# A change to a kernel

A Trainium2 kernel in raw Bass. Each change is traced through the code before it is run; then its result is given, and at the end why.

## The inputs

From the reference program:

~~~python
kernel_name = 'mk_adaln_d1_jaxref_r4_9c84b6'
~~~

The reference program's inputs, by name, type and shape:

~~~text
L0_attn_X: float32 [4, 512, 512]
L0_attn_W_in: float32 [1536, 512]
L0_attn_b_in: float32 [1536]
L0_attn_W_out: float32 [512, 512]
L0_attn_b_out: float32 [512]
L0_ffn_gate_w: float32 [64, 512]
L0_ffn_gu_w: float32 [64, 256, 512]
L0_ffn_dp_w: float32 [64, 512, 128]
L0_ffn_sh_gate_w: float32 [128, 512]
L0_ffn_sh_up_w: float32 [128, 512]
L0_ffn_sh_down_w: float32 [512, 128]
L0_ffn_sh_gate1_w: float32 [1, 512]
L0_c: float32 [4, 512]
L0_wmod: float32 [512, 3072]
~~~

## The kernel

This version passes the check below. Parts that the changes do not touch are left out, as marked.

~~~python
from contextlib import ExitStack
import numpy as np
import concourse.bass as bass
from concourse import mybir
ALU = mybir.AluOpType
ACT = mybir.ActivationFunctionType
F32 = mybir.dt.float32
BF16 = mybir.dt.bfloat16
I32 = mybir.dt.int32
U32 = mybir.dt.uint32
P = 128
BATCH = 4
SEQ = 512
D = 512
KC = D // P
TPB = SEQ // P
TOKENS = BATCH * SEQ
TILES = TOKENS // P
# ... lines 19 to 21 left out
TOPK = 8
INNER = 128
EV = EXPERTS + 1
GU = 2 * INNER
WROW = KC * GU + D
WSLOTS = 4
SLOT_COLS = TOKENS // P
PAD_ID = TOKENS
ROWS = TOKENS + P
EXPERT_TILES = TOKENS * TOPK // P + EXPERTS
PLAN = EXPERT_TILES + 8
ROUND = 8
AHEAD = 5
YBUFS = 4
# ... lines 36 to 47 stand in the diff
    def mark(self, ins):
        ins.then_inc(self.sem, 1)
        self.n += 1
        return self.start + self.n
def build(nc, x_in, w_in, b_col, b_row, w_out, b_out, gates, experts, c_t, w_mod, tables, rope_rows,
# ... lines 53 to 59 stand in the diff
        def sb(name, shape, dt=F32):
            return ctx.enter_context(nc.sbuf_tensor(name, shape, dt))
        def sem(name):
            return ctx.enter_context(nc.semaphore(name))
        x = sb("x", [P, TILES * D])
        front = sb("front", [P, KC * NMOD * D])
        region = [front[:, i * KC * D:(i + 1) * KC * D] for i in range(NMOD)]
        wmod = [region[i].rearrange("p (k d) -> p k d", k=KC) for i in (0, 3, 4, 1, 2, 5)]
        hT = region[0].rearrange("p (k s) -> p k s", k=KC)
# ... lines 69 to 78 left out
        wqkv = sb("wqkv", [P, KC * 3 * D])
        win = wqkv[:, :].rearrange("p (k e) -> p k e", k=KC)
# ... lines 81 to 91 left out
        rows_g = sb("rows_g", [P, BATCH, D])
        gate_w = sb("gate_w", [P, KC, EV])
        const = sb("const", [P, CONSTS])
        ident = const[:, C_ID:C_ID + P]
# ... lines 96 to 98 left out
        tbl = sb("tbl", [P, DUMMY_COL + 1, 2], I32)
# ... lines 100 to 119 left out
        topv = sb("topv", [P, TPB, TOPK])
        topi = sb("topi", [P, TPB, TOPK], U32)
        topif = sb("topif", [P, TPB, TOPK])
# ... lines 123 to 126 left out
        etop = sb("etop", [P, TPB, TOPK])
# ... lines 128 to 131 left out
        gate_sh = sb("gate_sh", [P, TILES])
        rank_all = sb("rank_all", [P, TPB, EV])
        pick = region[5][:, 0:D].rearrange("p (k e) -> p k e", k=TOPK)
        rank_f = sb("rank_f", [P, TPB, TOPK])
        rank_i = sb("rank_i", [P, TPB, TOPK], I32)
        idx_i = sb("idx_i", [P, TPB, TOPK], I32)
        place_r = sb("place_r", [P, TPB, TOPK], I32)
        place_q = sb("place_q", [P, TPB, TOPK], I32)
        place_e = sb("place_e", [P, TPB, TOPK], I32)
        place = [sb(f"place{i}", [P, TPB, TOPK], I32) for i in range(2)]
        pay = [sb(f"pay{i}", [P, TPB, TOPK, 2], I32) for i in range(2)]
        zrow = sb("zrow", [P, D])
# ... lines 144 to 150 left out
        plan_f = sb("plan_f", [1, 2, PLAN])
        plan = sb("plan", [1, 2, PLAN], I32)
        cum_i = sb("cum_i", [1, EV], I32)
        rounds_f = sb("rounds_f", [1, 1])
        rounds_i = sb("rounds_i", [1, 1], I32)
        xg = [a[:, i, :] for a in (xn, h2) for i in range(TPB)]
        gid = sb("gid", [P, ROUND], I32)
        sid = sb("sid", [P, ROUND], I32)
        wgt = sb("wgt", [P, ROUND])
# ... lines 160 to 169 stand in the diff
        mod_t = [shared_w[0:BATCH, i * D:(i + 1) * D] for i in range(3)]
        bank = [ctx.enter_context(nc.psum_tensor(f"bank{i}", [P, 512], F32)) for i in range(8)]
        mod_bank = [bank[m][0:BATCH, :] for m in (0, 1, 4, 6, 7, 0)]
        s_const = sem("s_const")
        s_small = sem("s_small")
        s_wmod = [sem(f"s_wmod{i}") for i in range(NMOD)]
        s_x0 = sem("s_x0")
        s_x1 = sem("s_x1")
        s_xrest = sem("s_xrest")
# ... lines 179 to 185 left out
        s_zero = sem("s_zero")
# ... lines 187 to 189 left out
        s_tbl = [sem(f"s_tbl{i}") for i in range(4)]
        s_fill = sem("s_fill")
# ... lines 192 to 244 left out
        s_rk = sem("s_rk")
        s_rd = sem("s_rd")
        s_pay = sem("s_pay")
        s_place = sem("s_place")
        s_cnt = sem("s_cnt")
        s_ntile = sem("s_ntile")
        s_cum = sem("s_cum")
        s_past = sem("s_past")
        s_flat = sem("s_flat")
# ... lines 254 to 260 stand in the diff
        s_T = sem("s_T")
        s_xT = sem("s_xT")
        s_G = sem("s_G")
        s_sl = sem("s_sl")
        s_in = sem("s_in")
        s_I = sem("s_I")
# ... lines 267 to 275 stand in the diff
        x_view = x_in.rearrange("(b i p) d -> b p i d", i=TPB, p=P)
# ... lines 277 to 283 stand in the diff
            return mod_rows[b, m * D:(m + 1) * D].unsqueeze(0).to_broadcast([P, D])
        def apart(eng):
            eng.nop(nofuse=True)
        def finish_h2(eng, b):
            eng.wait_ge(s_rows_b, 32 * (b + 1))
            eng.wait_ge(s_tpC, KC * (b + 1))
            for i in range(TPB):
                eng.tensor_tensor(h2[:, i, :], h2[:, i, :], rows_b[:, 0, :], ALU.mult).then_inc(s_h2m, 1)
                eng.wait_ge(s_h2m, TPB * b + i + 1)
                eng.tensor_tensor(h2[:, i, :], h2[:, i, :], rows_b[:, 1, :], ALU.add).then_inc(s_h2, 1)
        def rounds_used(eng):
            return eng.value_load(rounds_i[0:1, 0:1], min_val=0, max_val=ROUNDS - 1) + 1
        block = ctx.enter_context(nc.Block())
        @block.sync
        def _(sp):
            sp.dma_start(cT[:, :], c_t).then_inc(s_small, 16)
            sp.dma_start(bqc[:, :], b_col).then_inc(s_small, 16)
            sp.dma_start(bout_r, b_out.to_broadcast([BATCH, D])).then_inc(s_small, 16)
# ... lines 302 to 304 left out
            sp.dma_start(x_tiles[:, 0:TPB, :], x_view[0]).then_inc(s_x0, 16)
            load_wmod(1)
            sp.dma_start(const[:, :], tables).then_inc(s_const, 16)
            load_wmod(2)
            sp.dma_start(win[:, :, D:3 * D], w_in[:, :, D:3 * D]).then_inc(s_win[1], 16)
            sp.dma_start(bias_kv[:, :, :], b_row.unsqueeze(0).to_broadcast([P, 2, D])).then_inc(s_att, 16)
# ... lines 311 to 323 left out
            def store_rows(half):
                sp.wait_ge(s_modr, half + 1)
                sp.dma_start(mod_rows[:, :].rearrange("b (m d) -> b m d", m=NMOD)[:, 3 * half:3 * half + 3, :],
# ... lines 327 to 330 left out
            sp.dma_start(x_tiles[:, TPB:2 * TPB, :], x_view[1]).then_inc(s_x1, 16)
            for m in range(3, NMOD):
                load_wmod(m)
            for b in range(2, BATCH):
                sp.dma_start(x_tiles[:, b * TPB:(b + 1) * TPB, :], x_view[b]).then_inc(s_xrest, 16)
            store_rows(1)
            load_rows_b(0)
            for b in range(BATCH):
                sp.dma_start(rows_g[:, b, :], mod_row(5, b)).then_inc(s_rows_g, 16)
            sp.dma_start(shared_w[:, :], experts[0]).then_inc(s_shw, 16)
# ... lines 341 to 349 stand in the diff
                load_rows_a(b)
            next_rows_a(1)
            for b in range(BATCH):
                if b + 2 < BATCH:
                    next_rows_a(b + 2)
                sp.wait_ge(s_h2, TPB * (b + 1))
                sp.dma_start(h2_view[b], h2[:, :, :]).then_inc(s_h2w, 16)
                if b + 1 < BATCH:
                    load_rows_b(b + 1)
            def load_w(e):
                slot = (e & (WSLOTS - 1)) * WROW
                sp.dma_start(wqkv[:, bass.ds(slot, WROW)], experts[bass.ds(e, 1)].rearrange("o p w -> (o p) w")).then_inc(s_w, 16)
# ... lines 362 to 365 left out
            for done in s_scat:
                sp.wait_ge(done, 16 * TOPK * TILES // 2)
            for i in range(4):
                n = EXPERTS * SLOT_COLS // 4
                sp.dma_start(tbl[:, SLOT_COLS + i * n:SLOT_COLS + (i + 1) * n, :],
                             slots[:, :].rearrange("(p c) w -> p c w", p=P)[:, i * n:(i + 1) * n, :]).then_inc(s_tbl[i], 16)
            sp.wait_ge(s_plan, 2)
            with sp.Fori(WSLOTS + 1, EV) as e:
                done = sp.value_load(cum_i[0:1, bass.ds(e - WSLOTS, 1)], min_val=1, max_val=EXPERT_TILES)
                sp.wait_ge(s_d, done)
                apart(sp)
                sp.wait_ge(s_w, 16 * e - 16)
                apart(sp)
# ... lines 379 to 402 stand in the diff
                for i in range(TPB):
                    g = x_at(b * TPB + i)
                    pool.wait_ge(s_rows_a, 48 * (b + 1))
                    pool.wait_ge(s_xn, TPB * b + i + 1)
                    if i:
                        pool.wait_ge(s_res, TPB * b + i)
                    elif b:
                        pool.wait_ge(s_res, TPB * b)
                    apart(pool)
                    a = t.mark(pool.tensor_tensor(pool_t, xn[:, i, :], rows_a[:, 1, :], ALU.mult))
                    c = t.mark(pool.tensor_tensor(g, g, rows_a[:, 2, :], ALU.add))
                    pool.wait_ge(s_pres, c)
                    apart(pool)
                    pool.tensor_tensor(g, g, pool_t, ALU.add).then_inc(s_res, 1)
            def scatter(b):
                for i in range(TPB):
                    pool.wait_ge(s_place, 2 * (b + 1 + (i if b == BATCH - 1 else 0)))
                    for k in range(TOPK):
                        pool.indirect_dma_start(
                            out=slots[:, :], out_offset=bass.IndirectOffsetOnAxis(ap=place[b % 2][:, i, k:k + 1], axis=0),
                            in_=pay[b % 2][:, i, k, :], in_offset=None).then_inc(s_scat[b % 2], 16)
# ... lines 424 to 428 left out
            scatter(0)
            finish_h2(pool, 1)
            residual(3)
            scatter(1)
            finish_h2(pool, 2)
            scatter(2)
            scatter(3)
            pool.wait_ge(s_tbl[0], 16)
# ... lines 437 to 445 stand in the diff
                apart(pool)
# ... lines 447 to 474 stand in the diff
                with pool.If(r < used):
# ... lines 476 to 484 stand in the diff
            sc.activation(silu_c[:, :], cT[:, :], ACT.Silu).then_inc(s_silu, 1)
            def take_root(b, n):
                sc.wait_ge(s_var[n], b + 1)
                sc.activation(root[:, n, :], var[:, n, :], ACT.Sqrt).then_inc(s_root[n], 1)
            def norm1(b):
                take_root(b, 0)
                sc.wait_ge(s_mv, b + 1)
                if b:
                    sc.wait_ge(s_tpA, KC * b)
                    sc.wait_ge(s_res, TPB * b)
                for i in range(TPB):
                    sc.activation(xn[:, i, :], x_at(b * TPB + i), ACT.Identity, bias=shift[:, i:i + 1],
                                  scale=rstd[:, i:i + 1]).then_inc(s_xn, 1)
            def turned_h(b):
# ... lines 499 to 501 left out
                for c in range(KC):
                    sc.wait_ge(s_tpA, KC * b + c + 1)
                    at = c * BATCH + b
                    sc.activation(hT[:, c, :], bank[c % 2][:, :], ACT.Identity, bias=firstc[:, at:at + 1],
                                  scale=firstc[:, KC * BATCH + at:KC * BATCH + at + 1]).then_inc(s_hT, 1)
# ... lines 507 to 524 left out
            def norm2(b):
# ... lines 526 to 529 left out
                for i in range(TPB):
                    sc.activation(h2[:, i, :], x_at(b * TPB + i), ACT.Identity, bias=shift2[:, i:i + 1],
                                  scale=rstd2[:, i:i + 1]).then_inc(s_xn2, 1)
            def turned_h2(b):
                if b:
                    sc.wait_ge(s_shg, b)
                for c in range(KC):
                    sc.wait_ge(s_tpC, KC * b + c + 1)
                    at = c * BATCH + b
                    sc.activation(h2T[:, c, :], bank[c % 2][:, :], ACT.Identity, scale=secondc[:, at:at + 1],
                                  bias=secondc[:, KC * BATCH + at:KC * BATCH + at + 1]).then_inc(s_h2T, 1)
# ... lines 541 to 576 left out
                if b != BATCH - 2:
                    shared_silu(b)
            def take_x(t, s):
                sc.wait_ge(s_T, t + 1)
                if not (isinstance(t, int) and t < 4):
                    sc.wait_ge(s_G, t - 3)
                sc.activation(h2T[:, s % 4, :], bank[s % 2][:, :], ACT.Copy).then_inc(s_xT, 1)
            def silu(t, s):
                sc.wait_ge(s_G, t + 1)
# ... lines 586 to 598 stand in the diff
                    round_act(r)
        @block.vector
        def _(ve):
            def step(t, ins):
                ve.wait_ge(t.sem, t.mark(ins))
            t0 = Tally(s_v)
            ve.memset(ones_bf[:, :], 1.0).then_inc(s_cst, 1)
            ve.memset(ones1[:, :], 1.0).then_inc(s_cst, 1)
            ve.memset(mask[:, :, 0:1], 1.0).then_inc(s_cst, 1)
            ve.memset(seen[:, TPB, :], 0.0).then_inc(s_cst, 1)
            def one_over_root(t, n, to):
                step(t, ve.reciprocal(to, root[:, n, :]))
                step(t, ve.tensor_tensor(corr[:, n, :], to, to, ALU.mult))
                step(t, ve.tensor_tensor(corr[:, n, :], corr[:, n, :], var[:, n, :], ALU.mult))
                step(t, ve.tensor_scalar(corr[:, n, :], corr[:, n, :], -0.5, 1.5, ALU.mult, ALU.add))
            def stats1(b):
                t = Tally(s_vl, (2 * TPB + 5) * b)
# ... lines 616 to 618 left out
                for i in range(TPB):
                    a = t.mark(ve.bn_stats(stats[:, i, :], x_at(b * TPB + i)))
# ... lines 621 to 625 left out
                ve.tensor_scalar(var[:, 0, :], mean_var[:, :, 1], LN_EPS, None, ALU.add).then_inc(s_var[0], 1)
                ve.wait_ge(s_root[0], b + 1)
                one_over_root(t, 0, rstd[:, :])
                step(t, ve.tensor_tensor(rstd[:, :], rstd[:, :], corr[:, 0, :], ALU.mult))
                ve.scalar_tensor_tensor(out=shift[:, :], in0=mean_var[:, :, 0], scalar=-1.0, in1=rstd[:, :],
                                        op0=ALU.mult, op1=ALU.mult).then_inc(s_mv, 1)
# ... lines 632 to 634 left out
            ve.tensor_copy(tri_bf[:, :], const[:, C_TRI:C_TRI + P]).then_inc(s_cst, 1)
            ve.wait_ge(s_mod, 2)
            t0.mark(ve.tensor_copy(first[0], mod_bank[0]))
            step(t0, ve.tensor_scalar(first[1], mod_bank[1], 1.0, None, ALU.add))
# ... lines 639 to 641 left out
            def away_from_zero(m, to):
                g = mod_bank[m]
                ve.wait_ge(s_mod, m + 1)
                t0.mark(ve.tensor_scalar(mod_t[0], g, 0.0, 2.0, ALU.is_ge, ALU.mult))
                step(t0, ve.tensor_scalar(mod_t[2], g, -1.0, 0.25, ALU.mult, ALU.max))
                step(t0, ve.tensor_tensor(mod_t[1], g, mod_t[2], ALU.max))
                step(t0, ve.tensor_scalar(mod_t[2], mod_t[0], -1.0, None, ALU.add))
                step(t0, ve.tensor_tensor(to, mod_t[2], mod_t[1], ALU.mult))
            away_from_zero(2, modr[0][:, 0, :])
            step(t0, ve.tensor_tensor(mod_t[0], bout_r, first[0], ALU.add))
            t0.mark(ve.tensor_tensor(modr[0][:, 1, :], modr[0][:, 0, :], first[1], ALU.mult))
            step(t0, ve.tensor_tensor(modr[0][:, 2, :], modr[0][:, 0, :], mod_t[0], ALU.mult))
# ... lines 654 to 656 left out
            def keys_values(b):
                t = Tally(s_va, VA * b)
                for i in range(TPB):
# ... lines 660 to 663 left out
                    t.mark(ve.tensor_tensor(kb, bank[2][:, :], bias_kv[:, 0, :], ALU.add))
                    ve.wait_ge(s_va, t.start + t.n)
                    ve.nop().then_inc(s_kvr, 1)
                    t.mark(ve.tensor_tensor(rope_t[:, 0:HALF], kb[:, HALF:ROT], ksin[:, i, 0:HALF], ALU.mult))
                    c = t.mark(ve.tensor_tensor(rope_t[:, HALF:ROT], kb[:, 0:HALF], ksin[:, i, HALF:ROT], ALU.mult))
                    ve.wait_ge(s_va, c)
                    step(t, ve.tensor_tensor(kb[:, 0:ROT], kb[:, 0:ROT], kcos[:, i, :], ALU.mult))
                    step(t, ve.tensor_tensor(kb[:, 0:ROT], kb[:, 0:ROT], rope_t[:, 0:ROT], ALU.add))
                    ve.nop().then_inc(s_kro, 1)
                    ve.wait_ge(s_kv, 2 * TPB * b + 2 * i + 2)
                    step(t, ve.tensor_tensor(vb, bank[3][:, :], bias_kv[:, 1, :], ALU.add))
# ... lines 675 to 677 left out
                    ve.tensor_tensor(kv[:, i, :], kb, vb, ALU.mult).then_inc(s_kvp, 1)
# ... lines 679 to 685 left out
                ve.tensor_tensor(krn[:, :], krn[:, :], corr[:, 2, :], ALU.mult).then_inc(s_rn, 1)
                assert t.n == VA, t.n
            def rope_queries(b):
                t = Tally(s_vq, VQ * b)
# ... lines 690 to 692 left out
                t.mark(ve.tensor_tensor(rope_q[0], qT[:, 1, :], qsin[:, :], ALU.mult))
                c = t.mark(ve.tensor_tensor(rope_q[1], qT[:, 0, :], qsin[:, :], ALU.mult))
                ve.wait_ge(s_vq, c)
                t.mark(ve.tensor_tensor(qT[:, 0, :], qT[:, 0, :], qcos[:, :], ALU.mult))
                c = t.mark(ve.tensor_tensor(qT[:, 1, :], qT[:, 1, :], qcos[:, :], ALU.mult))
                ve.wait_ge(s_vq, c)
                ve.tensor_tensor(qT[:, 0, :], qT[:, 0, :], rope_q[0], ALU.subtract).then_inc(s_qro, 1)
                ve.tensor_tensor(qT[:, 1, :], qT[:, 1, :], rope_q[1], ALU.add).then_inc(s_qro, 1)
                assert t.n == VQ - 1, t.n
            def weigh_w_out(b):
                t = Tally(s_vq, VQ * b + VQ - 1)
# ... lines 704 to 710 left out
                for k in range(KC):
                    ve.scalar_tensor_tensor(out=woa[:, k, :], in0=wo[:, k, :], scalar=asum[:, k:k + 1],
                                            in1=rows_a[:, 0, :], op0=ALU.mult, op1=ALU.mult).then_inc(s_woa, 1)
            VD = 1 + TPB * TOPK + 6
            def read_ranks(b):
                t = Tally(s_vd, VD * b)
                if b >= 2:
                    ve.wait_ge(s_scat[b % 2], 16 * TOPK * TPB * (b // 2))
# ... lines 719 to 722 left out
            def pick_ranks(t, i):
                for k in range(TOPK):
                    c = t.mark(ve.scalar_tensor_tensor(
                        out=pick[:, k, :], in0=const[:, C_IOTA:C_IOTA + EXPERTS], scalar=topif[:, i, k:k + 1],
                        in1=rank_all[:, i, 1:EV], op0=ALU.is_equal, op1=ALU.mult,
                        accum_out=rank_f[:, i, k:k + 1]))
                ve.wait_ge(s_vd, c)
            def make_pairs(t, b, i=None):
                at, n = (slice(None), TPB) if i is None else (slice(i, i + 1), 1)
                if i is None or i == 0:
                    t.mark(ve.reciprocal(rsum[:, :], esum[:, :]))
                step(t, ve.tensor_copy(rank_i[:, at, :], rank_f[:, at, :]))
                t.mark(ve.tensor_scalar(place_r[:, at, :], rank_i[:, at, :], P - 1, 10, ALU.bitwise_and, ALU.logical_shift_left))
                t.mark(ve.tensor_scalar(place_q[:, at, :], rank_i[:, at, :], 7, None, ALU.logical_shift_right))
# ... lines 737 to 744 stand in the diff
                                 rsum[:, at].unsqueeze(2).to_broadcast([P, n, TOPK]), ALU.mult).then_inc(s_place, 1)
                assert t.n == VD or i is not None, t.n
            VB = 3 * TPB + 5
            def add_x(b):
                t = Tally(s_vb, VB * b)
                early = b and b < BATCH - 1
                if early:
                    find = read_ranks(b - 1)
                    pick_ranks(find, 0)
# ... lines 754 to 756 left out
                for i in range(TPB):
                    g = x_at(b * TPB + i)
# ... lines 759 to 764 left out
                    step(t, ve.tensor_tensor(g, bank[4 + i % 2][:, :], g, ALU.add))
# ... lines 766 to 769 left out
                ve.tensor_scalar(var[:, 1, :], mean_var2[:, :, 1], LN_EPS, None, ALU.add).then_inc(s_var[1], 1)
                ve.wait_ge(s_root[1], b + 1)
                one_over_root(t, 1, rstd2[:, :])
                step(t, ve.tensor_tensor(rstd2[:, :], rstd2[:, :], corr[:, 1, :], ALU.mult))
                ve.scalar_tensor_tensor(out=shift2[:, :], in0=mean_var2[:, :, 0], scalar=-1.0,
                                        in1=rstd2[:, :], op0=ALU.mult, op1=ALU.mult).then_inc(s_mv2, 1)
                assert t.n == VB
            VC = 2 + 4 * TPB + 4
            def choose(b):
                t = Tally(s_vc, VC * b)
# ... lines 780 to 789 left out
                ve.tensor_scalar(ntop[:, :], topv[:, :, 0], -1.0, None, ALU.mult).then_inc(s_top, 1)
# ... lines 791 to 794 left out
                for i in range(TPB):
                    step(t, ve.tensor_tensor(seen[:, i + 1, :], seen[:, i, :], mask[:, i, :], ALU.add))
# ... lines 797 to 803 left out
                step(t, ve.tensor_scalar(sh1[:, :], esh[:, :], 1.0, None, ALU.add))
                ve.reciprocal(gate_sh[:, b * TPB:(b + 1) * TPB], sh1[:, :]).then_inc(s_gate, 1)
                assert t.n == VC, t.n
            def shared_inner(b):
# ... lines 808 to 810 left out
                ve.tensor_tensor(shared_inter[:, :], bank[3][:, :], shared_act[:, :], ALU.mult).then_inc(s_shi, 1)
            def shared_sum(b, tiles=range(TPB)):
                ve.wait_ge(s_rows_g, 16 * BATCH)
                for i in tiles:
                    g = b * TPB + i
                    ve.wait_ge(s_shd, g + 1)
                    if g:
                        ve.wait_ge(s_shx, g)
                    ve.scalar_tensor_tensor(out=shared_out, in0=bank[2 + i % 2][:, :], scalar=gate_sh[:, g:g + 1],
                                            in1=rows_g[:, b, :], op0=ALU.mult, op1=ALU.mult).then_inc(s_sht, 1)
                    ve.wait_ge(s_sht, g + 1)
                    ve.tensor_tensor(x_at(g), x_at(g), shared_out, ALU.add).then_inc(s_shx, 1)
# ... lines 823 to 827 left out
            t0.mark(ve.tensor_scalar(modr[1][:, 0, :], mod_bank[4], 1.0, None, ALU.add))
# ... lines 829 to 837 left out
            for b in range(BATCH):
# ... lines 839 to 845 left out
                if b == BATCH - 2:
                    shared_sum(b - 1, range(0, 2))
                    choose(b)
                    shared_sum(b - 1, range(2, TPB))
                elif b and b < BATCH - 1:
                    shared_sum(b - 1)
# ... lines 852 to 865 left out
                if b == BATCH - 1:
                    finish_h2(ve, b)
                    shared_sum(b - 1)
# ... lines 869 to 872 left out
            step(t0, ve.tensor_scalar(count_f[:, :], count_i[:, :], float(P - 1), None, ALU.add))
            step(t0, ve.tensor_copy(count_i[:, :], count_f[:, :]))
            step(t0, ve.tensor_scalar(tiles_i[:, :], count_i[:, :], 7, None, ALU.logical_shift_right))
# ... lines 876 to 878 left out
            step(t0, ve.tensor_scalar(col_step[:, :], tiles_f[:, :], -1.0, float(SLOT_COLS), ALU.mult, ALU.add))
            ve.tensor_copy(tiles_f[:, :], tiles_f[:, :]).then_inc(s_ntile, 1)
            ve.wait_ge(s_cum, 1)
            step(t0, ve.tensor_copy(cum[:, :], bank[6][0:EV, 1:2]))
            t0.mark(ve.tensor_copy(cum_i[:, :], bank[6][0:1, 8:8 + EV]))
            step(t0, ve.tensor_scalar(rounds_f[:, :], bank[6][0:1, 8 + EV - 1:8 + EV], -1.0, None, ALU.add))
            step(t0, ve.tensor_copy(rounds_i[:, :], rounds_f[:, :]))
            step(t0, ve.tensor_scalar(rounds_i[:, :], rounds_i[:, :], ROUND.bit_length() - 1, None, ALU.logical_shift_right))
            ve.tensor_scalar(past[:, :], const[0:EV, C_FLAT:C_FLAT + PLAN], cum[:, 0:1], None, ALU.is_ge).then_inc(s_past, 1)
            ve.wait_ge(s_flat, 1)
            t0.mark(ve.tensor_tensor(plan_f[:, 0, :], bank[7][0:1, 0:PLAN], const[0:1, C_FLAT:C_FLAT + PLAN], ALU.add))
            step(t0, ve.tensor_scalar(plan_f[:, 1, :], bank[7][0:1, 256:256 + PLAN], float(EV - 1), None, ALU.min))
# ... lines 891 to 909 stand in the diff
                if not (isinstance(t, int) and t < 2):
                    ve.wait_ge(s_I, t - 1)
                ve.scalar_tensor_tensor(out=inter[s % 2], in0=bank[2 + s % 2][:, INNER:GU],
                                        scalar=wgt[:, s:s + 1], in1=act[s % 2],
                                        op0=ALU.mult, op1=ALU.mult).then_inc(s_in, 1)
# ... lines 915 to 921 stand in the diff
                if not (isinstance(t, int) and t < 2):
                    ve.wait_ge(s_d, t - 1)
                ve.tensor_copy(iT[s % 2], bank[6 + s % 2][:, 0:P]).then_inc(s_iT, 1)
            def round_ve(r):
                for s in range(ROUND):
                    t = r * ROUND + s
                    if not (isinstance(t, int) and t < 2):
# ... lines 929 to 940 stand in the diff
                with ve.If(r < used):
                    round_ve(r)
# ... lines 943 to 953 stand in the diff
            def modulate(m):
                pe.wait_ge(s_wmod[m], 16)
                for k in range(KC):
                    mm = pe.matmul(mod_bank[m], silu_c[:, k * BATCH:(k + 1) * BATCH], wmod[m][:, k, :],
                                   start=(k == 0), stop=(k == KC - 1))
                mm.then_inc(s_mod, 1)
            modulate(0)
            modulate(1)
            pe.wait_ge(s_first, 1)
            pe.wait_ge(s_const, 16)
            for m in range(2):
                for c in range(KC):
                    at = (m * KC + c) * BATCH
                    mm = pe.transpose(bank[2][:, at:at + BATCH], first[m][:, c * P:(c + 1) * P], ident[0:BATCH, 0:BATCH])
            mm.then_inc(s_modT, 1)
            def turn_h(b):
                for c in range(KC):
# ... lines 971 to 976 left out
                    for i in range(TPB):
                        if c == 0:
                            pe.wait_ge(s_xn, TPB * b + i + 1)
                        mm = pe.transpose(bank[c % 2][:, i * P:(i + 1) * P], xn[:, i, c * P:(c + 1) * P], ident)
                    mm.then_inc(s_tpA, 1)
            def keys_values(b):
# ... lines 983 to 985 left out
                for i in range(TPB):
                    for j in range(2):
                        if i or b:
                            pe.wait_ge(s_kvr, 2 * TPB * b + 2 * (i - 1) + j + 1)
                        for k in range(KC):
                            mm = pe.matmul(bank[2 + j][:, :], hT[:, k, i * P:(i + 1) * P],
                                           win[:, k, (j + 1) * D:(j + 2) * D], start=(k == 0), stop=(k == KC - 1))
                        mm.then_inc(s_kv, 1)
            def queries(b):
                for c in range(KC):
# ... lines 996 to 999 left out
                    for k in range(KC):
                        mm = pe.matmul(bank[4 + c % 2][:, :], win[:, k, c * P:(c + 1) * P], hT[:, k, :],
                                       start=(k == 0), stop=(k == KC - 1))
                    mm.then_inc(s_q, 1)
            def sum_keys(b):
# ... lines 1005 to 1010 left out
                for c in range(KC):
                    for i in range(TPB):
                        mm = pe.matmul(bank[6][:, c:c + 1], kv[:, i, c * P:(c + 1) * P], krn[:, i:i + 1],
                                       start=(i == 0), stop=(i == TPB - 1))
                mm.then_inc(s_as, 1)
            def project(b):
# ... lines 1017 to 1019 left out
                for i in range(TPB):
                    if i >= 2:
                        pe.wait_ge(s_or, TPB * b + i - 1)
                    for k in range(KC):
                        mm = pe.matmul(bank[4 + i % 2][:, :], qT[:, k, i * P:(i + 1) * P], woa[:, k, :],
                                       start=(k == 0), stop=(k == KC - 1))
                    mm.then_inc(s_o, 1)
            def turn_h2(b):
# ... lines 1028 to 1031 left out
                for c in range(KC):
                    if c >= 2:
                        pe.wait_ge(s_h2T, KC * b + c - 1)
                    for i in range(TPB):
                        mm = pe.transpose(bank[c % 2][:, i * P:(i + 1) * P], h2[:, i, c * P:(c + 1) * P], ident)
                    mm.then_inc(s_tpC, 1)
            def score(b):
# ... lines 1039 to 1041 left out
                for i in range(TPB):
                    for k in range(KC):
                        mm = pe.matmul(bank[7][:, i * EV:(i + 1) * EV], h2T[:, k, i * P:(i + 1) * P], gate_w[:, k, :],
                                       start=(k == 0), stop=(k == KC - 1))
                    mm.then_inc(s_g, 1)
            def shared_gate_up(b):
# ... lines 1048 to 1051 left out
                for j in range(2):
                    for k in range(KC):
                        at = k * GU + j * INNER
                        mm = pe.matmul(bank[2 + j][:, :], shared_w[:, at:at + INNER], h2T[:, k, :],
                                       start=(k == 0), stop=(k == KC - 1))
                mm.then_inc(s_shg, 1)
# ... lines 1058 to 1077 left out
            for m in range(3, NMOD):
# ... lines 1079 to 1083 left out
            for m in range(2):
                for c in range(KC):
                    at = (m * KC + c) * BATCH
                    mm = pe.transpose(bank[0][:, at:at + BATCH], modr[1][:, m, c * P:(c + 1) * P], ident[0:BATCH, 0:BATCH])
            mm.then_inc(s_modT, 1)
# ... lines 1089 to 1126 left out
            pe.matmul(bank[6][0:EV, 1:2], const[0:EV, C_TRI65:C_TRI65 + EV], tiles_f[:, :], start=True, stop=True)
            pe.matmul(bank[6][0:1, 8:8 + EV], tiles_f[:, :], const[0:EV, C_TRI65:C_TRI65 + EV],
# ... lines 1129 to 1133 left out
            def turn(t, r, s):
                pe.wait_ge(s_xg[s], 16 * (r + 1))
                if not (isinstance(t, int) and t < 2):
                    pe.wait_ge(s_xT, t - 1)
                for k in range(KC):
                    mm = pe.transpose(bank[s % 2][:, k * P:(k + 1) * P], xg[s][:, k * P:(k + 1) * P], ident)
                mm.then_inc(s_T, 1)
            def gate_up(t, s, w):
                for k in range(KC):
                    mm = pe.matmul(bank[2 + s % 2][:, 0:GU], xT[s % 4][:, k, :], wqkv[:, bass.ds(w + k * GU, GU)],
                                   start=(k == 0), stop=(k == KC - 1))
                mm.then_inc(s_G, 1)
            def down(t, s, w):
                pe.wait_ge(s_iT, t + 1)
                if not (isinstance(t, int) and t < 2):
                    pe.wait_ge(s_y, t - 1)
                pe.matmul(bank[4 + s % 2][:, :], iT[s % 2], wqkv[:, bass.ds(w + KC * GU, D)],
                          start=True, stop=True).then_inc(s_d, 1)
            def turn_inter(t, s):
                pe.wait_ge(s_in, t + 1)
                if not (isinstance(t, int) and t < 2):
                    pe.wait_ge(s_iT, t - 1)
                pe.transpose(bank[6 + s % 2][:, 0:P], inter[s % 2], ident).then_inc(s_I, 1)
            def expert_of(t):
                e = pe.value_load(plan[0:1, 1, bass.ds(t, 1)], min_val=1, max_val=EXPERTS)
                return (e & (WSLOTS - 1)) * WROW, e * 16
            def round_pe(r):
                again = not isinstance(r, int)
                w, loaded = {}, {}
                w[0], loaded[0] = expert_of(r * ROUND)
                for s in range(ROUND):
                    t = r * ROUND + s
                    turn(t + 1, r + (s + 1) // ROUND, (s + 1) % ROUND)
# ... lines 1167 to 1173 left out
                    if s + 1 < ROUND:
                        w[s + 1], loaded[s + 1] = expert_of(t + 1)
                    if again or t >= 1:
                        down(t - 1, (s - 1) % 2, w[s - 1])
            pe.wait_ge(s_plan, 2)
            pe.wait_ge(s_shx, TILES)
            turn(0, 0, 0)
            round_pe(0)
            used = rounds_used(pe)
            with pe.Fori(1, ROUNDS) as r:
                with pe.If(r < used):
                    round_pe(r)
# ... lines 1186 to 1191 stand in the diff
    c[:, C_TRI:C_TRI + P] = np.triu(np.ones((P, P)), 1)
# ... lines 1193 to 1199 stand in the diff
    sin = np.sin(freqs.astype(np.float64)).astype(np.float32)
    by_row = lambda a: np.ascontiguousarray(a.reshape(TPB, P, ROT).transpose(1, 0, 2))
    rows = np.stack([by_row(np.concatenate([cos, cos], 1)), by_row(np.concatenate([-sin, sin], 1))])
    cols = np.ascontiguousarray(np.stack([cos.T, sin.T]))
    return c, rows, cols
def _layout(i):
    g = {n: np.asarray(a) for n, a in i.items()}
    order = np.concatenate([np.arange(0, ROT, 2), np.arange(1, ROT, 2), np.arange(ROT, D)])
    qkv = np.concatenate([order, D + order, 2 * D + order])
    chunks = lambda a: np.ascontiguousarray(a.reshape(KC, P, -1).transpose(1, 0, 2))
# ... lines 1210 to 1212 left out
    gates = chunks(np.concatenate([g["L0_ffn_sh_gate1_w"], g["L0_ffn_gate_w"]]).T)
    gu = np.concatenate([np.concatenate([g["L0_ffn_sh_gate_w"], g["L0_ffn_sh_up_w"]])[None], g["L0_ffn_gu_w"]])
    gu = gu.transpose(0, 2, 1).reshape(EV, KC, P, GU).transpose(0, 2, 1, 3).reshape(EV, P, KC * GU)
    dp = np.concatenate([g["L0_ffn_sh_down_w"][None], g["L0_ffn_dp_w"]]).transpose(0, 2, 1)
    experts = np.ascontiguousarray(np.concatenate([gu, dp], 2))
    c_t = np.ascontiguousarray(g["L0_c"].reshape(BATCH, KC, P).transpose(2, 1, 0).reshape(P, -1))
    w_mod = chunks(g["L0_wmod"])
    c, rows, cols = _constants()
    return {
        "x": np.ascontiguousarray(g["L0_attn_X"].reshape(TOKENS, D)), "w_in": w_in,
        "b_col": np.ascontiguousarray(b_in[:D].reshape(KC, P).T), "b_row": np.ascontiguousarray(b_in[D:].reshape(2, D)),
        "w_out": w_out, "b_out": g["L0_attn_b_out"].reshape(1, D), "gates": gates, "experts": experts, "c_t": c_t, "w_mod": w_mod,
        "tables": c, "rope_rows": rows, "rope_cols": cols,
    }
def kernel(**inputs):
# ... lines 1228 to 1231 left out
    for name, a in _layout(inputs).items():
        arrays[f"in_{name}"] = a
        args.append(nc.dram_tensor(f"in_{name}", a.shape, mybir.dt.from_np(a.dtype), kind="ExternalInput").ap())
    out = nc.dram_tensor("out_dram", (TOKENS, D), F32, kind="ExternalOutput").ap()
    build(nc, *args, out)
    r = _run(nc, [arrays], core_ids=[0])
    return r.results[0]["out_dram"].reshape(BATCH, SEQ, D)
~~~

## The check

Each version is built for the chip and then run in the instruction-level simulator with its race detector on. The run must end, and the outputs must be finite and agree with the reference within bounds. A version can fail by a data race, a semaphore race, a deadlock, NaN or inf, wrong values, a read of memory that it has not written, or a refusal by the build. The simulator fills memory that was never written with NaN and refuses most reads of bytes that still belong to an earlier tile.

## Change 1, to the kernel above

~~~diff
--- before.py
+++ after.py
@@ -36,12 +36,14 @@
 ROUNDS = EXPERT_TILES // ROUND
 assert AHEAD <= ROUND == PLAN - EXPERT_TILES
 DUMMY_COL = EV * SLOT_COLS
+BACK = 4
+BY_PE = 6
 NMOD = 6
 LN_EPS = 1e-5
 NEG = -3.0e38
 C_ID, C_TRI, C_TRI65, C_IOTA, C_FLAT = 0, 128, 256, 256 + EV, 256 + EV + EXPERTS
 C_TOK = C_FLAT + PLAN
-CONSTS = C_TOK + TILES
+CONSTS = C_TOK + TILES * TOPK
 class Tally:
     def __init__(self, sem, start=0):
         self.sem, self.start, self.n = sem, start, 0
@@ -53,7 +55,7 @@
           rope_cols, out):
     slots = nc.dram_tensor("slot_table", [P * EXPERTS * SLOT_COLS, 2], I32)
     h2_rows = nc.dram_tensor("h2_rows", [ROWS, D], F32)
-    acc = [nc.dram_tensor(f"ffn_sum{i}", [ROWS, D], F32) for i in range(2)]
+    y_rows = nc.dram_tensor("y_rows", [ROWS * TOPK, D], F32)
     mod_rows = nc.dram_tensor("mod_rows", [BATCH, NMOD * D], F32)
     ctx = ExitStack()
     with ctx:
@@ -160,10 +162,8 @@
         xT = [h2T[:, i, :].rearrange("p (k t) -> p k t", k=KC) for i in range(4)]
         act, inter, iT = ([region[5][:, (2 * j + i) * P:(2 * j + i + 1) * P] for i in range(2)] for j in range(3))
         yb = [region[4][:, i * D:(i + 1) * D] for i in range(YBUFS)]
-        sum_a = front[:, 0:TILES * D].rearrange("p (g d) -> p g d", g=TILES)
-        b_front = (KC * NMOD - TILES)
-        sum_b = [front[:, TILES * D:].rearrange("p (g d) -> p g d", g=b_front)[:, g, :] if g < b_front else
-                 wqkv[:, (g - b_front) * D:(g - b_front + 1) * D] for g in range(TILES)]
+        back = [(front[:, i * TOPK * D:(i + 1) * TOPK * D] if i < 3 else wqkv[:, 0:TOPK * D])
+                .rearrange("p (k d) -> p k d", k=TOPK) for i in range(BACK)]
         modr = [h2[0:BATCH, 0:3, :], h2T[0:BATCH, 0:3, :]]
         bout_r = h2[0:BATCH, 3, :]
         first = [h2T[0:BATCH, 3, :], shared_inter[0:BATCH, :]]
@@ -254,7 +254,6 @@
         s_plan = sem("s_plan")
         s_w = sem("s_w")
         s_xg = [sem(f"s_xg{i}") for i in range(ROUND)]
-        s_ids = sem("s_ids")
         s_gid = sem("s_gid")
         s_sid = sem("s_sid")
         s_wgt = sem("s_wgt")
@@ -267,9 +266,9 @@
         s_iT = sem("s_iT")
         s_d = sem("s_d")
         s_y = sem("s_y")
-        s_sc = [sem("s_sc0"), sem("s_sc1")]
-        s_fl = [sem(f"s_fl{i}") for i in range(TILES // 2)]
-        s_fs = sem("s_fs")
+        s_sc = [sem(f"s_sc{i}") for i in range(YBUFS)]
+        s_fl = [[sem(f"s_fl{i}a"), sem(f"s_fl{i}b")] for i in range(BACK)]
+        s_ft = sem("s_ft")
         s_fm = sem("s_fm")
         s_fo = sem("s_fo")
         s_out = sem("s_out")
@@ -277,7 +276,7 @@
         out_view = out.rearrange("(g p) d -> p g d", p=P)
         x_tiles = x[:, :].rearrange("p (g d) -> p g d", g=TILES)
         h2_view = h2_rows[0:TOKENS, :].rearrange("(b i p) d -> b p i d", i=TPB, p=P)
-        acc_view = [a[0:TOKENS, :].rearrange("(g p) d -> p g d", p=P) for a in acc]
+        y_view = y_rows[0:TOKENS * TOPK, :].rearrange("(g p k) d -> g p k d", p=P, k=TOPK)
         def x_at(g):
             return x[:, bass.ds(g * D, D)]
         def mod_row(m, b):
@@ -341,9 +340,6 @@
             sp.wait_ge(s_fill, 2)
             sp.dma_start(slots[:, :].rearrange("(p c) w -> p c w", p=P), tbl[:, 0:EXPERTS * SLOT_COLS, :]).then_inc(s_prefill, 16)
             sp.dma_start(h2_rows[TOKENS:ROWS, :], zrow[:, :]).then_inc(s_zero, 16)
-            for a in acc:
-                sp.dma_start(a[:, :].rearrange("(g p) d -> p g d", p=P),
-                             zrow[:, :].unsqueeze(1).to_broadcast([P, ROWS // P, D])).then_inc(s_zero, 16)
             def next_rows_a(b):
                 sp.wait_ge(s_woa, KC * b)
                 sp.wait_ge(s_res, TPB * b)
@@ -379,24 +375,27 @@
                 load_w(e)
             sp.wait_ge(s_w, 16 * EXPERTS)
             used = rounds_used(sp)
-            for added in s_sc:
-                sp.wait_ge(added, used * (16 * ROUND // 2))
+            for landed in s_sc:
+                sp.wait_ge(landed, used * (16 * ROUND // YBUFS))
             apart(sp)
-            for g in range(0, TILES, 2):
-                sp.dma_start(sum_a[:, g:g + 2, :], acc_view[0][:, g:g + 2, :]).then_inc(s_fl[g // 2], 16)
-                base, at = (front, TILES + g) if g < b_front else (wqkv, g - b_front)
-                sp.dma_start(base[:, at * D:(at + 2) * D].rearrange("p (g d) -> p g d", g=2),
-                             acc_view[1][:, g:g + 2, :]).then_inc(s_fl[g // 2], 16)
-            for g in range(0, TILES, 2):
-                sp.wait_ge(s_fo, g + 2)
-                sp.dma_start(out_view[:, g:g + 2, :], x_tiles[:, g:g + 2, :]).then_inc(s_out, 16)
-            sp.wait_ge(s_out, 16 * TILES // 2)
+            def read_back(g):
+                for h in range(2):
+                    ks = slice(h * TOPK // 2, (h + 1) * TOPK // 2)
+                    sp.dma_start(back[g % BACK][:, ks, :], y_view[g, :, ks, :]).then_inc(s_fl[g % BACK][h], 16)
+            for g in range(BACK):
+                read_back(g)
+            for g in range(TILES):
+                sp.wait_ge(s_fo, g + 1)
+                if g + BACK < TILES:
+                    read_back(g + BACK)
+                sp.dma_start(out_view[:, g:g + 1, :], x_tiles[:, g:g + 1, :]).then_inc(s_out, 16)
+            sp.wait_ge(s_out, 16 * TILES)
         @block.gpsimd
         def _(pool):
             pool.memset(tbl[:, :, :], 0).then_inc(s_pres, 1)
             pool.memset(zrow[:, :], 0.0).then_inc(s_fill, 1)
             pool.wait_ge(s_pres, 1)
-            pool.iota(tbl[:, :, 0], pattern=[[0, DUMMY_COL + 1]], base=PAD_ID, channel_multiplier=1).then_inc(s_fill, 1)
+            pool.iota(tbl[:, :, 0], pattern=[[0, DUMMY_COL + 1]], base=PAD_ID * TOPK, channel_multiplier=TOPK).then_inc(s_fill, 1)
             PRES = 2 * TPB
             def residual(b):
                 t = Tally(s_pres, PRES * b + 1)
@@ -437,9 +436,7 @@
             pool.wait_ge(s_plan, 2)
             pool.wait_ge(s_h2w, 16 * BATCH)
             pool.wait_ge(s_tpC, KC * BATCH)
-            pool.wait_ge(s_zero, 48)
-            def added(r, s, back):
-                return 16 * (ROUND // 2) * r + 16 * (s // 2 - back // 2 + 1)
+            pool.wait_ge(s_zero, 16)
             def gather(t, s):
                 if not (isinstance(t, int) and t < ROUND):
                     pool.wait_ge(s_T, t - ROUND + 1)
@@ -447,28 +444,22 @@
                 pool.indirect_dma_start(
                     out=xg[s], out_offset=None, in_=h2_rows[:, :],
                     in_offset=bass.IndirectOffsetOnAxis(ap=gid[:, s:s + 1], axis=0)).then_inc(s_xg[s], 16)
-            def first_gather(t):
-                col = pool.value_load(plan[0:1, 0, bass.ds(t, 1)], min_val=0, max_val=DUMMY_COL)
-                pool.tensor_copy(gid[:, t:t + 1], tbl[:, bass.ds(col, 1), 0]).then_inc(s_ids, 1)
-                pool.wait_ge(s_ids, t + 1)
-                gather(t, t)
-            def add_rows(t, r, s):
+            def put_rows(t, s):
                 pool.wait_ge(s_sid, t + 1)
                 pool.wait_ge(s_y, t + 1)
-                if not (isinstance(t, int) and t < 2):
-                    pool.wait_ge(s_sc[s % 2], added(r, s, 2))
                 apart(pool)
                 pool.indirect_dma_start(
-                    out=acc[s % 2][:, :], out_offset=bass.IndirectOffsetOnAxis(ap=sid[:, s:s + 1], axis=0),
-                    in_=yb[s % YBUFS], in_offset=None, compute_op=ALU.add).then_inc(s_sc[s % 2], 16)
+                    out=y_rows[:, :], out_offset=bass.IndirectOffsetOnAxis(ap=sid[:, s:s + 1], axis=0),
+                    in_=yb[s % YBUFS], in_offset=None).then_inc(s_sc[s % YBUFS], 16)
             for n in range(AHEAD):
-                first_gather(n)
+                pool.wait_ge(s_gid, n + 1)
+                gather(n, n)
             def round_pool(r):
                 for s in range(ROUND):
                     n = s + AHEAD
-                    pool.wait_ge(s_gid, r * ROUND + s + 1)
+                    pool.wait_ge(s_gid, r * ROUND + n + 1)
                     gather(r * ROUND + n, n % ROUND)
-                    add_rows(r * ROUND + s, r, s)
+                    put_rows(r * ROUND + s, s)
             round_pool(0)
             used = rounds_used(pool)
             with pool.Fori(1, ROUNDS) as r:
@@ -476,9 +467,6 @@
                     round_pool(r)
             for n in range(AHEAD):
                 pool.wait_ge(s_xg[n], used * 16 + 16)
-            for g in range(TILES):
-                pool.wait_ge(s_fl[g // 2], 32)
-                pool.tensor_tensor(sum_a[:, g, :], sum_a[:, g, :], sum_b[g], ALU.add).then_inc(s_fs, 1)
         @block.scalar
         def _(sc):
             sc.wait_ge(s_small, 48)
@@ -586,13 +574,23 @@
                 if not (isinstance(t, int) and t < 2):
                     sc.wait_ge(s_in, t - 1)
                 sc.activation(act[s % 2], bank[2 + s % 2][:, 0:INNER], ACT.Silu).then_inc(s_sl, 1)
+            def own_pairs(t, r, s):
+                col = sc.value_load(plan[0:1, 0, bass.ds(t, 1)], min_val=0, max_val=DUMMY_COL)
+                if not (isinstance(t, int) and t < ROUND):
+                    sc.wait_ge(s_in, t - ROUND + 1)
+                    sc.wait_ge(s_sc[s % YBUFS], 16 * (ROUND // YBUFS) * r + 16 * (s // YBUFS - 1))
+                sc.activation(wgt[:, s:s + 1], tbl[:, bass.ds(col, 1), 1].bitcast(F32), ACT.Copy).then_inc(s_wgt, 1)
+                sc.activation(sid[:, s:s + 1], tbl[:, bass.ds(col, 1), 0], ACT.Copy).then_inc(s_sid, 1)
             def round_act(r):
                 for s in range(ROUND):
                     take_x(r * ROUND + s + 1, s + 1)
+                    own_pairs(r * ROUND + s, r, s)
                     silu(r * ROUND + s, s)
             take_x(0, 0)
+            sc.wait_ge(s_plan, 2)
+            for i in range(4):
+                sc.wait_ge(s_tbl[i], 16)
             round_act(0)
-            sc.wait_ge(s_plan, 2)
             used = rounds_used(sc)
             with sc.Fori(1, ROUNDS) as r:
                 with sc.If(r < used):
@@ -737,8 +735,8 @@
                 step(t, ve.tensor_scalar(place_e[:, at, :], idx_i[:, at, :], 4, None, ALU.logical_shift_left))
                 step(t, ve.tensor_tensor(place_q[:, at, :], place_q[:, at, :], place_e[:, at, :], ALU.bitwise_or))
                 ve.tensor_tensor(place[b % 2][:, at, :], place_q[:, at, :], place_r[:, at, :], ALU.bitwise_or).then_inc(s_place, 1)
-                ids_at = C_TOK + b * TPB + (i or 0)
-                t_ids = const[:, ids_at:ids_at + n].unsqueeze(2).to_broadcast([P, n, TOPK])
+                ids_at = C_TOK + (b * TPB + (i or 0)) * TOPK
+                t_ids = const[:, ids_at:ids_at + n * TOPK].rearrange("p (n k) -> p n k", k=TOPK)
                 ve.tensor_copy(pay[b % 2][:, at, :, 0], t_ids).then_inc(s_pay, 1)
                 ve.wait_ge(s_pay, b + 1 + (i or 0))
                 ve.tensor_tensor(pay[b % 2][:, at, :, 1].bitcast(F32), etop[:, at, :],
@@ -891,19 +889,12 @@
             step(t0, ve.tensor_scalar(plan_f[:, 0, :], plan_f[:, 0, :], float(DUMMY_COL), None, ALU.min))
             ve.tensor_copy(plan[:, 0, :], plan_f[:, 0, :]).then_inc(s_plan, 1)
             ve.tensor_copy(plan[:, 1, :], plan_f[:, 1, :]).then_inc(s_plan, 1)
-            shared_sum(BATCH - 1)
-            def column(t):
-                return ve.value_load(plan[0:1, 0, bass.ds(t, 1)], min_val=0, max_val=DUMMY_COL)
-            def next_ids(t, s):
-                col = column(t + AHEAD)
-                n = (s + AHEAD) % ROUND
-                if not (isinstance(t, int) and t + AHEAD < ROUND):
-                    ve.wait_ge(s_T, t + AHEAD - ROUND + 1)
-                ve.tensor_copy(gid[:, n:n + 1], tbl[:, bass.ds(col, 1), 0]).then_inc(s_gid, 1)
-            def own_ids(t, s):
-                col = column(t)
-                ve.tensor_copy(wgt[:, s:s + 1], tbl[:, bass.ds(col, 1), 1].bitcast(F32)).then_inc(s_wgt, 1)
-                ve.tensor_copy(sid[:, s:s + 1], tbl[:, bass.ds(col, 1), 0]).then_inc(s_sid, 1)
+            def tokens(t, n):
+                col = ve.value_load(plan[0:1, 0, bass.ds(t, 1)], min_val=0, max_val=DUMMY_COL)
+                if not (isinstance(t, int) and t < ROUND):
+                    ve.wait_ge(s_T, t - ROUND + 1)
+                ve.tensor_scalar(gid[:, n:n + 1], tbl[:, bass.ds(col, 1), 0], TOPK.bit_length() - 1, None,
+                                 ALU.logical_shift_right).then_inc(s_gid, 1)
             def gated(t, s):
                 ve.wait_ge(s_wgt, t + 1)
                 ve.wait_ge(s_sl, t + 1)
@@ -915,7 +906,7 @@
             def take_y(t, r, s):
                 ve.wait_ge(s_d, t + 1)
                 if not (isinstance(t, int) and t < YBUFS):
-                    ve.wait_ge(s_sc[s % 2], 16 * (ROUND // 2) * r + 16 * (s // 2 - YBUFS // 2 + 1))
+                    ve.wait_ge(s_sc[s % YBUFS], 16 * (ROUND // YBUFS) * r + 16 * (s // YBUFS))
                 ve.tensor_copy(yb[s % YBUFS], bank[4 + s % 2][:, :]).then_inc(s_y, 1)
             def take_inter(t, s):
                 ve.wait_ge(s_I, t + 1)
@@ -929,12 +920,14 @@
                         take_y(t - 2, r if s >= 2 else r - 1, (s - 2) % ROUND)
                     if not (isinstance(t, int) and t < 1):
                         take_inter(t - 1, (s - 1) % 2)
-                    next_ids(t, s)
-                    own_ids(t, s)
+                    tokens(t + AHEAD, (s + AHEAD) % ROUND)
                     gated(t, s)
             ve.wait_ge(s_plan, 2)
             for i in range(4):
                 ve.wait_ge(s_tbl[i], 16)
+            for n in range(AHEAD):
+                tokens(n, n)
+            shared_sum(BATCH - 1)
             round_ve(0)
             used = rounds_used(ve)
             with ve.Fori(1, ROUNDS) as r:
@@ -943,11 +936,15 @@
             take_y(used * ROUND - 2, used - 1, ROUND - 2)
             take_inter(used * ROUND - 1, ROUND - 1)
             take_y(used * ROUND - 1, used - 1, ROUND - 1)
+            tf = Tally(s_fm)
             for g in range(TILES):
-                ve.wait_ge(s_fs, g + 1)
-                ve.tensor_tensor(sum_a[:, g, :], sum_a[:, g, :], rows_g[:, g // TPB, :], ALU.mult).then_inc(s_fm, 1)
-                ve.wait_ge(s_fm, g + 1)
-                ve.tensor_tensor(x_at(g), x_at(g), sum_a[:, g, :], ALU.add).then_inc(s_fo, 1)
+                part = back[g % BACK]
+                ve.wait_ge(s_fl[g % BACK][1], 16 * (g // BACK + 1))
+                step(tf, ve.tensor_tensor(part[:, 6, :], part[:, 6, :], part[:, 7, :], ALU.add))
+                ve.wait_ge(s_ft, g + 1)
+                step(tf, ve.tensor_tensor(part[:, 6, :], part[:, 6, :], bank[g % BACK][:, :], ALU.add))
+                step(tf, ve.tensor_tensor(part[:, 6, :], part[:, 6, :], rows_g[:, g // TPB, :], ALU.mult))
+                ve.tensor_tensor(x_at(g), x_at(g), part[:, 6, :], ALU.add).then_inc(s_fo, 1)
         @block.tensor
         def _(pe):
             pe.wait_ge(s_silu, 1)
@@ -1186,6 +1183,14 @@
             end = used * ROUND
             turn_inter(end - 1, 1)
             down(end - 1, 1, expert_of(end - 1)[0])
+            for g in range(TILES):
+                if g >= BACK:
+                    pe.wait_ge(s_fo, g - BACK + 1)
+                for k in range(BY_PE):
+                    if k % (TOPK // 2) == 0:
+                        pe.wait_ge(s_fl[g % BACK][k // (TOPK // 2)], 16 * (g // BACK + 1))
+                    mm = pe.matmul(bank[g % BACK][:, :], ident, back[g % BACK][:, k, :], start=(k == 0), stop=(k == BY_PE - 1))
+                mm.then_inc(s_ft, 1)
 def _constants():
     c = np.zeros((P, CONSTS), np.float32)
     c[:, C_ID:C_ID + P] = np.eye(P)
@@ -1193,7 +1198,8 @@
     c[:EV, C_TRI65:C_TRI65 + EV] = np.triu(np.ones((EV, EV)))
     c[:, C_IOTA:C_IOTA + EXPERTS] = np.arange(EXPERTS)
     c[:, C_FLAT:C_FLAT + PLAN] = np.arange(PLAN)
-    c[:, C_TOK:C_TOK + TILES] = np.arange(TILES)[None, :] * P + np.arange(P)[:, None]
+    tok = np.arange(TILES)[None, :] * P + np.arange(P)[:, None]
+    c[:, C_TOK:] = (tok[:, :, None] * TOPK + np.arange(TOPK)).reshape(P, -1)
     inv = (1.0 / np.float32(10000.0) ** (np.arange(0, ROT, 2, dtype=np.float32) / np.float32(ROT))).astype(np.float32)
     freqs = np.arange(SEQ, dtype=np.float32)[:, None] * inv[None, :]
     cos = np.cos(freqs.astype(np.float64)).astype(np.float32)
~~~

### Trace

1. Hunks in order.
 - Constants: BACK=4, BY_PE=6; CONSTS grows from C_TOK+16 to C_TOK+128.
 - DRAM: the two `acc` tensors go; `y_rows` [17408, 512] comes.
 - `back[0..3]` lies over `front` and `wqkv`, replacing `sum_a`/`sum_b`.
 - Semaphores: `s_ids` and `s_fs` go, `s_ft` comes, `s_sc` becomes four, `s_fl` becomes 4x2.
 - `y_view` replaces `acc_view`; the zero fill of `acc` goes.
 - SP tail: waits on four `s_sc`, `read_back`, one output DMA per tile.
 - Pool: iota scaled by 8, `s_zero` 16, `put_rows` is a plain scatter, gathers wait on `s_gid`, the sum tail goes.
 - ACT: `own_pairs` writes `wgt` and `sid`; the plan wait moves up and four table waits come.
 - DVE: ids from const, `tokens` with a shift, `shared_sum(3)` moved, new tail.
 - PE: identity matmuls into banks 0..3.
 - `_constants`: ids are token*8+k.

2. Constants. TOPK=8 and P=128, so EXPERT_TILES = 128+EXPERTS. With `c[:, C_TOK:]` 128 wide, `(tok*8 + arange(8))` of shape (128,16,8) reshapes to (128,128). The slice `ids_at = C_TOK + (b*4+i)*8` of width 8n, rearranged to [P,n,8], ends at C_TOK+128 for b=3, i=3. It grows SBUF by 448 bytes per partition; the total cannot be formed. Net semaphore growth is one.

3. Do ids fit? The largest real id is 2047*8+7=16383 and the largest pad id is (2048+127)*8=17400, below 17408. Shifted right by 3 they give the token, or 2048+p, inside ROWS=2176. The `iota` base 16384 with multiplier 8 gives this on every column. The shift is int32 in and out, the form `place_q` uses.

4. Pad row read: `h2_rows[TOKENS:ROWS]` is written under `s_zero`, now one DMA, so `wait_ge(s_zero, 16)` is its full count.

5. Is `gid` ready and free? Preamble: DVE `tokens(0..4)` bring `s_gid` to 5; Pool waits 1..5. Round 0, s=0: DVE `tokens(5,5)`, Pool waits 0+5+1=6. At s=3, `tokens(8,0)` waits `s_T`>=1: transpose 0 needed `s_xg[0]`, so gather 0 has read gid[0]. Round r, s=7: n=12, Pool waits 8r+13; DVE has produced 8r+7+5+1. The counts agree.

6. `sid` and `wgt` reuse. At t=8 (r=1, s=0), `own_pairs` waits `s_in`>=1 and `s_sc[0]` >= 32-16=16, which is scatter 0. At t=15, s=7, the wait is `s_sc[3]` >= 32, scatters 3 and 7. Right. ACT Copy of an int32 id passes through fp32; 17400 is exact. The columns read are covered by ACT's new `s_plan` and four `s_tbl` waits, placed before `round_act(0)`.

7. Can increments from two scatters confuse `s_sc`? Scatter t and t+4 share one. `take_y(t+4)` waits 16*(2r + s//4); at s=4, r=0 that is 16, scatter 0. `put_rows` waits `s_y`, so scatter 4 is issued only after scatter 0 landed. One is in flight per semaphore, as the Trainium skill's DMA page wants. At s=0, r=1 the wait is 32: scatters 0 and 4. Good.

8. Deadlock? Pool iteration t issues gather t+5, then scatter t, which needs `take_y(t)` in DVE step t+2. That step needs `s_d` t+1 from PE step t+1, whose `turn(t+2)` uses gather t+2, issued at Pool iteration t-3. `own_pairs(t+1)` needs scatter t-7 only. `take_y(t)` needs scatter t-4. No loop closes. Moving `shared_sum(3)` behind the table waits adds dependence on SP's table loads, which follow `s_scat`; SP lines 362 to 365 are left out. PE's `turn(0)` still waits `s_shx` TILES, and DVE supplies this before `round_ve(0)`.

9. Scatter order in DRAM. `put_rows` lost its `s_sc` wait. Do scatters t and t+1 meet? Real ids are unique for token and k, so real rows never collide. Within one scatter pad rows differ by p. Between scatters they do not: a partly filled tile and a nearby one, or two DUMMY_COL tiles at the end of the last round, both write row (2048+p)*8. Up to four scatters have no completion wait between them, and the DMA page says nothing but semaphores orders two DMAs. The pad data is zero (weight 0 makes `inter` 0, hence `yb` 0), and `y_view` stops at row 16384, so no value depends on it. It is a formal write-write overlap in rows nobody reads. Whether the detector resolves indirect rows is not shown; the eight unwaited scatters to `slots` per tile pass, though their rows are distinct.

10. SP tail. Each `s_sc` is awaited at used*32: two scatters per round each. `back[0..2]` cover 3*4096=12288 columns, exactly `front`; `back[3]` is wqkv 0:4096. Last readers: yb (scatters landed), act/inter/iT and weights through s_I, s_iT, s_d, s_y, s_sc. Weight loads are awaited by `s_w`. Every real row of `y_rows` is written once, so no unwritten row is read.

11. PE tail. g=0 waits `s_fl[0][0]`>=16, at k=4 `s_fl[0][1]`>=16. Bank 0 was last read by ACT `take_x(end)`, queued before `silu(end-1)`, which feeds the chain to the last scatter. Bank 3 was read by `gated(end-1)`, in the same chain. g=4 waits `s_fo`>=1, and `read_back(4)` also follows it. g=15 waits `s_fo`>=12 and `s_fl[3]`>=64. Start at k=0 clears the bits, k=1..5 accumulate; each output is one 2 KiB bank.

12. DVE tail. Part 6 and 7 lie in half 1, which `s_fl[..][1]` covers. PE reads only k=0..5, so the in-place sum into part 6 does not clash. Each `step` waits its own `s_fm` count. The PSUM add has one PSUM input. `s_fo` g+1 follows `s_ft` g+1, so `read_back(g+4)` overwrites nothing live. `s_out` totals 16*16=256 and is awaited in full.

13. Weighing. Values, counts and space show no fault. The riskiest new access is the scatter into `y_rows` with no order on the pad rows; real rows are closed by `tok*8 + k`, and reads by SP's wait on all four `s_sc`. The pad overlap is the one open race, harmless in value. The forecast is a pass, with a data race as the alternative.

Verdict before the run: it passes the check (chance of passing: 66 in 100).

### Result

The version failed with a data race.

~~~text
RaceCondition: Single-core race (core 0)
WRITE(y_rows) without proper synchronization with prior op WRITE(y_rows) that updates s_sc2 to 16, but this WRITE only waited on s_sc2 >= 0. Both are SDMA packets (numbered per (queue, engine) ring, over the whole run, in the order their producers registered them): prior is packet #138 on SWDGE queue 0 (qPoolDynamic) engine 4; current is packet #144 on SWDGE queue 0 (qPoolDynamic) engine 4: same ring (engine 4), but no packet from #138 up to (not including) #144 carries DMB or WB, and a bit on the later packet itself orders nothing before it. Remedy: DMB or WB on the earlier packet (or one bet [cut]
Prior Instruction I-918 :  PL DMACopy out=[dt.float32@y_rows_set:[[512, 17408], [1, 512]]] in=[dt.float32@front_set+9216:[[12288, 128], [1, 512]], dt.int32@sid_set+2:[[8, 128], [1, 1]], R[Pool_last_index_916]] queue=qPoolDynamic mode=Copy oob_is_err=True cce_op=AluOpType.bypass single_packet=False ant_dge_precooked=False  update:S[s_sc2]+=16
Current Instruction I-954 :  PL DMACopy out=[dt.float32@y_rows_set:[[512, 17408], [1, 512]]] in=[dt.float32@front_set+8704:[[12288, 128], [1, 512]], dt.int32@sid_set+5:[[8, 128], [1, 1]], R[Pool_last_index_952]] queue=qPoolDynamic mode=Copy oob_is_err=True cce_op=AluOpType.bypass single_packet=False ant_dge_precooked=False  update:S[s_sc1]+=16
~~~

## Trying a fix

Step 9 found this overlap. Packets #138 and #144 belong to scatters 2 (`sid` column 2, `s_sc2`) and 5 (column 5, `s_sc1`), whose likely shared rows are pads. The dropped `put_rows` wait must return, against scatter t-1, because neighbouring dummy tiles collide too.

~~~diff
--- before.py
+++ after.py
@@ -445,7 +445,9 @@
                     out=xg[s], out_offset=None, in_=h2_rows[:, :],
                     in_offset=bass.IndirectOffsetOnAxis(ap=gid[:, s:s + 1], axis=0)).then_inc(s_xg[s], 16)
-            def put_rows(t, s):
+            def put_rows(t, r, s):
                 pool.wait_ge(s_sid, t + 1)
                 pool.wait_ge(s_y, t + 1)
+                if not (isinstance(t, int) and t < 1):
+                    pool.wait_ge(s_sc[(s - 1) % YBUFS], 16 * (ROUND // YBUFS) * r + 16 * ((s - 1) // YBUFS + 1))
                 apart(pool)
                 pool.indirect_dma_start(
@@ -460,5 +462,5 @@
                     pool.wait_ge(s_gid, r * ROUND + n + 1)
                     gather(r * ROUND + n, n % ROUND)
-                    put_rows(r * ROUND + s, s)
+                    put_rows(r * ROUND + s, r, s)
             round_pool(0)
             used = rounds_used(pool)
~~~

Scatter 5 now waits `s_sc[0]` >= 32, which is scatter 4, and by the same rule scatters 0 to 3 landed before it. At s=0 the wait is `s_sc[3]` >= 32r, the last scatter of the round before. The awaited scatter is already issued, so no cycle is added, and no memory or semaphore is. The remaining risk is a fault hidden in the new tail, such as the reuse of banks 0 to 3. A pass is likely. Chance of passing: 82 in 100.

The patched version passed the check.

The run confirms that ordering each scatter behind the one before it clears the race; it was not run on a chip. The patch cures the fault for the check but over-orders: scatters of real rows, already distinct, also lose their overlap. "must return, against scatter t-1" is too strong, since pad ids kept distinct among scatters in flight would also do. The patched tail passed as a whole.

## Why change 1 failed

Within one ring a write after an earlier write is not ordered, and nothing is ordered across engines; as the Trainium skill's DMA page has it, the completion wait is the author's ordering. Before the change `added(r, s, 2)` ordered the adds within each `acc`, and alternate tiles used different tensors. A chip could reorder the pad writes, but `y_view` stops at row 16384, so the output is unharmed (not run).

On a chip. Only the checker objects to this; by the code and the pages no harm to the result on a chip follows (not run).

The trace in hindsight. The forecast was wrong. Step 9 found the overlap, then called it "a formal write-write overlap in rows nobody reads", and step 13 weighed it towards a pass because it is "harmless in value".

The check fails on a race itself, whatever the bytes are worth. The open question, whether the detector resolves indirect rows, did not favour a pass: comparing whole tensors would also find overlapping scatters, and comparing rows finds shared pads. The `slots` scatters were weak comfort, since step 9 itself noted that their rows are distinct. That they pass unwaited suggests that the detector compares rows, and in `y_rows` the pads share rows.

The printed code was enough: the `iota` repeats the same pad ids in all columns, the change removed the scatter's wait, and `take_y` waits only for the scatter four tiles back. The recounts in steps 5, 6 and 7 hold. The patched version still names the same pad rows, but its writes to them are ordered.

To carry over. When a change drops the completion wait between indirect scatters into one tensor, list the padding ids along with the real ones; if two scatters in flight can write the same row, count it as a race even where the row is never read.
